# Chunked GRU over 128 steps, its states added to the input

A Trainium2 kernel in Tile, and a series of changes to it. Each change is traced through the code, then its result is given.

The kernel keeps the 64-row state on 128 partitions, the two 256-column halves stacked, and runs 128 unrolled steps. `slots[R]`, `slots[Z]`, `slots[H_]` and `slot_p` are regions of the PSUM tiles `rc` and `zp`; `seed` copies the input part of a gate from `G[t]` into the first three on ScalarE, and the PE then adds the recurrent products. The input parts come from `first` for step 0, from `plain` for steps 1 to 7 and afterwards from seven-product block batches, whose units `fill` issues into four `scratch` banks between the recurrent products and whose results `read_out` collects on ScalarE and VectorE. GpSimd combines the batch results into the `cp` tiles, which alternate between two one-slot tags, and adds each `h_new` to the `x` row in `xr` that a DMA later writes out. Dependences tracked on tiles and the release of their slots order the engines.

## The reference

~~~python
import numpy as np
import jax
import jax.numpy as jnp
def _softmax(x, axis=-1):
    return jax.nn.softmax(x, axis=axis)
def _gelu(x):
    return jax.nn.gelu(x, approximate=True)
def _silu(x):
    return jax.nn.silu(x)
def _sigmoid(x):
    return jax.nn.sigmoid(x)
def _layernorm(x, axis=-1, eps=1e-05):
    m = jnp.mean(x, axis=axis, keepdims=True)
    v = jnp.var(x, axis=axis, keepdims=True)
    return (x - m) / jnp.sqrt(v + eps)
def _scatter_add(tgt, idx, src, axis=0):
    return tgt.at[idx].add(src)
def _segment_sum(src, seg, n):
    return jax.ops.segment_sum(src, seg, n)
kernel_name = 'mk_cond_resid_d1_seqx_r2_fb1bed'
def setup_inputs(seed: int=0):
    np.random.seed(seed)
    _w = jnp.asarray
    def _rec_inputs():
        import jax
        import jax.numpy as jnp
        _rk = jax.random.key(seed)
        x = -0.000125 + 0.9999 * jax.random.normal(jax.random.fold_in(_rk, 1), (64, 128, 512), jnp.float32)
        _lenS = 128 - jax.random.randint(jax.random.fold_in(_rk, 7), (64,), 0, max(1, 128 // 4) + 1, jnp.int32)
        _lenS2 = 128 - jax.random.randint(jax.random.fold_in(_rk, 8), (64,), 0, max(1, 128 // 4) + 1, jnp.int32)
        cond_1024 = -0.00493535 + 1.00056 * jax.random.normal(jax.random.fold_in(_rk, 11), (64, 512), jnp.float32)
        return (x, cond_1024)
    x, cond_1024 = _rec_inputs()
    def _L0_cond_setup():
        import jax, jax.numpy as jnp
        import numpy as np
        INPUT_DIM = 512
        HIDDEN_DIM = 512
        CHUNK_SIZE = 4
        def _linear_params(key, fan_in, fan_out):
            kw, kb = jax.random.split(key)
            bound = 1.0 / np.sqrt(fan_in)
            W = jax.random.uniform(kw, (fan_in, fan_out), jnp.float32, -bound, bound)
            b = jax.random.uniform(kb, (fan_out,), jnp.float32, -bound, bound)
            return (W, b)
        def _gru_forward(x, h0, Wz, bz, Wr, br, Wh, bh, Wp, bp):
            B, T, D = x.shape
            t = jnp.arange(T)
            do_prop = ((t + 1) % CHUNK_SIZE == 0) & (t < T - 1)
            xs = jnp.transpose(x, (1, 0, 2))
            def step(h, inp):
                x_t, prop = inp
                comb = jnp.concatenate([x_t, h], axis=-1)
                z = jax.nn.sigmoid(comb @ Wz + bz)
                r = jax.nn.sigmoid(comb @ Wr + br)
                comb2 = jnp.concatenate([x_t, r * h], axis=-1)
                h_cand = jnp.tanh(comb2 @ Wh + bh)
                h_new = (1.0 - z) * h + z * h_cand
                h_next = jnp.where(prop, jnp.tanh(h_new @ Wp + bp), h_new)
                return (h_next, h_new)
            _, ys = jax.lax.scan(step, h0, (xs, do_prop))
            return jnp.transpose(ys, (1, 0, 2))
        key = jax.random.key(seed)
        ks = jax.random.split(key, 6)
        x = jax.random.normal(ks[0], (64, 256, INPUT_DIM), jnp.float32)
        h0 = jax.random.normal(ks[1], (64, HIDDEN_DIM), jnp.float32)
        Wz, bz = _linear_params(ks[2], INPUT_DIM + HIDDEN_DIM, HIDDEN_DIM)
        Wr, br = _linear_params(ks[3], INPUT_DIM + HIDDEN_DIM, HIDDEN_DIM)
        Wh, bh = _linear_params(ks[4], INPUT_DIM + HIDDEN_DIM, HIDDEN_DIM)
        Wp, bp = _linear_params(ks[5], HIDDEN_DIM, HIDDEN_DIM)
        return {'x': x, 'h0': h0, 'Wz': Wz, 'bz': bz, 'Wr': Wr, 'br': br, 'Wh': Wh, 'bh': bh, 'Wp': Wp, 'bp': bp}
    _L0_cond_all = _L0_cond_setup()
    _L0_cond_in = {k: v for k, v in _L0_cond_all.items() if k in ('Wz', 'bz', 'Wr', 'br', 'Wh', 'bh', 'Wp', 'bp')}
    del _L0_cond_all
    return {'x': x, 'cond_1024': cond_1024, 'L0_cond_Wz': _L0_cond_in['Wz'], 'L0_cond_bz': _L0_cond_in['bz'], 'L0_cond_Wr': _L0_cond_in['Wr'], 'L0_cond_br': _L0_cond_in['br'], 'L0_cond_Wh': _L0_cond_in['Wh'], 'L0_cond_bh': _L0_cond_in['bh'], 'L0_cond_Wp': _L0_cond_in['Wp'], 'L0_cond_bp': _L0_cond_in['bp']}
def reference(x, cond_1024, L0_cond_Wz, L0_cond_bz, L0_cond_Wr, L0_cond_br, L0_cond_Wh, L0_cond_bh, L0_cond_Wp, L0_cond_bp):
    import jax
    import jax.numpy as jnp
    def _L0_cond_ref(x, h0, Wz, bz, Wr, br, Wh, bh, Wp, bp):
        import jax, jax.numpy as jnp
        import numpy as np
        INPUT_DIM = 512
        HIDDEN_DIM = 512
        CHUNK_SIZE = 4
        def _linear_params(key, fan_in, fan_out):
            kw, kb = jax.random.split(key)
            bound = 1.0 / np.sqrt(fan_in)
            W = jax.random.uniform(kw, (fan_in, fan_out), jnp.float32, -bound, bound)
            b = jax.random.uniform(kb, (fan_out,), jnp.float32, -bound, bound)
            return (W, b)
        def _gru_forward(x, h0, Wz, bz, Wr, br, Wh, bh, Wp, bp):
            B, T, D = x.shape
            t = jnp.arange(T)
            do_prop = ((t + 1) % CHUNK_SIZE == 0) & (t < T - 1)
            xs = jnp.transpose(x, (1, 0, 2))
            def step(h, inp):
                x_t, prop = inp
                comb = jnp.concatenate([x_t, h], axis=-1)
                z = jax.nn.sigmoid(comb @ Wz + bz)
                r = jax.nn.sigmoid(comb @ Wr + br)
                comb2 = jnp.concatenate([x_t, r * h], axis=-1)
                h_cand = jnp.tanh(comb2 @ Wh + bh)
                h_new = (1.0 - z) * h + z * h_cand
                h_next = jnp.where(prop, jnp.tanh(h_new @ Wp + bp), h_new)
                return (h_next, h_new)
            _, ys = jax.lax.scan(step, h0, (xs, do_prop))
            return jnp.transpose(ys, (1, 0, 2))
        return _gru_forward(x, h0, Wz, bz, Wr, br, Wh, bh, Wp, bp)
    x = x + _L0_cond_ref(x, cond_1024, L0_cond_Wz, L0_cond_bz, L0_cond_Wr, L0_cond_br, L0_cond_Wh, L0_cond_bh, L0_cond_Wp, L0_cond_bp)
    return x
_drawn_inputs = setup_inputs
def setup_inputs(seed=0):
    import zlib
    import numpy as np
    out = dict(_drawn_inputs(seed))
    spreads = {}
    factors = {'L0_cond_bz': 28.431,
     'L0_cond_Wr': 23.515,
     'L0_cond_br': 64.0,
     'L0_cond_bh': 4.394,
     'L0_cond_bp': 7.723}
    for name, (base, spread) in spreads.items():
        noise = np.random.default_rng([zlib.crc32(name.encode()), seed]).standard_normal(out[name].shape)
        drawn = base * np.exp(spread * noise) if base else spread * noise
        out[name] = jnp.asarray(drawn.astype(out[name].dtype))
    for name, factor in factors.items():
        out[name] = (out[name] * factor).astype(out[name].dtype)
    return out
~~~

## The kernel

This version passes the check below.

~~~python
from contextlib import ExitStack
import concourse.bass as bass
import concourse.tile as tile
from concourse import mybir
from concourse.bass import ts
from concourse.masks import make_identity
from concourse._compat import with_exitstack
F32 = mybir.dt.float32
BF16 = mybir.dt.bfloat16
U16 = mybir.dt.uint16
AF = mybir.ActivationFunctionType
PSUM = bass.MemoryType.PSUM
@with_exitstack
def kernel_body(
    ctx: ExitStack,
    tc: tile.TileContext,
    x: bass.AP,
    h0: bass.AP,
    Wz: bass.AP,
    bz: bass.AP,
    Wr: bass.AP,
    br: bass.AP,
    Wh: bass.AP,
    bh: bass.AP,
    Wp: bass.AP,
    bp: bass.AP,
    out: bass.AP,
):
    nc = tc.nc
    B, T, D = x.shape
    H = h0.shape[1]
    P = 128
    S = 2
    N = H // S
    C = N // P
    K = D // P
    Q4 = 4
    CHUNK = 4
    FIRST = 2
    R, Z, H_ = range(3)
    assert B * S == P and D == H and T % 8 == 0
    const = ctx.enter_context(tc.tile_pool(name="const", bufs=1))
    xrp = ctx.enter_context(tc.tile_pool(name="xr", bufs=2))
    one = ctx.enter_context(tc.tile_pool(name="one", bufs=1))
    xtp = ctx.enter_context(tc.tile_pool(name="xt", bufs=2))
    mbp = ctx.enter_context(tc.tile_pool(name="mb", bufs=3))
    two = ctx.enter_context(tc.tile_pool(name="two", bufs=2))
    ps_c = ctx.enter_context(tc.tile_pool(name="ps_c", bufs=1, space=PSUM))
    ps_tr = ctx.enter_context(tc.tile_pool(name="ps_tr", bufs=2, space=PSUM))
    ctx.enter_context(tc.manual_schedule())
    ident = const.tile([P, P], F32, name="ident")
    make_identity(nc, ident)
    ones = const.tile([1, B], F32, name="ones")
    nc.gpsimd.memset(ones, 1.0)
    ident16 = const.tile([P, P], BF16, name="ident16")
    nc.vector.tensor_copy(ident16, ident)
    wx = const.tile([P, K, 3, H], F32, name="wx")
    wh = [const.tile([P, K, H], F32, name=f"wh_{i}") for i in range(3)]
    wp = const.tile([P, K, H], F32, name="wp")
    tw = {n: const.tile([P, S, S, 3, P], F32, name=f"tw_{n}") for n in (2, 3, 4)}
    tt = const.tile([P, 7, 3, S, 3, P // 2], F32, name="tt")
    gates_in = (Wr, Wz, Wh)
    bias_row = tt.rearrange("p a b c d e -> p (a b c d e)")[0:1, : 4 * H].rearrange(
        "p (i n) -> p i n", i=4
    )
    def load_x(tile_, t0, n, j=0):
        for s in range(S):
            nc.sync.dma_start(
                out=tile_[s * B : (s + 1) * B, j : j + n, :], in_=x[:, t0 : t0 + n, ts(s, N)]
            )
    def load_w(wt, w, k0, k1, eng):
        eng.dma_start(
            out=wt[:, k0:k1, :],
            in_=w[k0 * P : k1 * P, :].rearrange("(k p) n -> p k n", p=P),
        )
    xr = {}
    def new_xr(g):
        xr[g] = xrp.tile([P, Q4, N], F32, tag="xr", name=f"xr_{g}")
    for i, b in enumerate((br, bh, bz, bp)):
        nc.scalar.dma_start(out=bias_row[:, i, :], in_=b.rearrange("(o n) -> o n", o=1))
    h_init = two.tile([P, N], F32, tag="h", name="h_init")
    new_xr(0)
    load_x(xr[0], 0, 2)
    for i in range(3):
        for k in (0, 2):
            load_w(wx[:, :, i, :], gates_in[i], k, k + 2, nc.sync if k == 0 else nc.scalar)
        if i == 0:
            for s in range(S):
                nc.scalar.dma_start(out=h_init[s * B : (s + 1) * B, :], in_=h0[:, ts(s, N)])
    for i in range(3):
        for k in (0, 2):
            load_w(wh[i], gates_in[i][D:, :], k, k + 2, nc.sync)
        if i == 0:
            load_x(xr[0], 2, 2, 2)
    dummy = const.tile([1, 1], F32, name="dummy")
    nc.scalar.activation(dummy, ones[:, 0:1], AF.Sigmoid)
    new_xr(1)
    load_x(xr[1], 4, 4)
    early = {}
    for g in (2, 3):
        early[g] = mbp.tile([P, 2, 2, 3, P], F32, tag="mb", name=f"early_{g}").rearrange(
            "p a b c d -> p (a b c d)"
        )[:, : Q4 * N].rearrange("p (t n) -> p t n", t=Q4)
    load_x(early[2], 8, 4)
    load_w(wp, Wp, 0, 4, nc.sync)
    load_x(early[3], 12, 4)
    rc = ps_c.tile([P, 2, N], F32, name="rc")
    zp = ps_c.tile([P, 2, N], F32, name="zp")
    slots = (rc[:, 0, :], zp[:, 0, :], rc[:, 1, :])
    slot_p = zp[:, 1, :]
    scratch = [ps_c.tile([P, 2 * N], F32, name=f"scratch_{n}") for n in "qrax"]
    q_ps, r_ps, a_ps, x_ps = (
        s[:, : 6 * P // 2].rearrange("p (m g u) -> p m g u", m=2, g=3) for s in scratch
    )
    bias = const.tile([P, C, 4, P], F32, name="bias")
    def cut(ps):
        return ps.rearrange("p (c n) -> p c n", c=C)
    for a, ps in enumerate((rc, zp)):
        for s in range(S):
            nc.tensor.matmul(
                ps[s * B : (s + 1) * B, :, :],
                lhsT=ones,
                rhs=bias_row[:, 2 * a : 2 * a + 2, ts(s, N)],
                start=True,
                stop=True,
            )
    for i, ps in ((R, slots[R]), (H_, slots[H_]), (Z, slots[Z]), (3, slot_p)):
        nc.vector.tensor_copy(bias[:, :, i, :], cut(ps))
    bias0 = bias[:, 0, 0:3, :]
    bias_d = const.tile([P, 3, P], F32, name="bias_d")
    nc.gpsimd.tensor_sub(bias_d, bias[:, 1, 0:3, :], bias0)
    def products(ps, lhs, rhs, start=False):
        for s in range(S):
            nc.tensor.matmul(
                ps[s * B : (s + 1) * B],
                lhsT=lhs,
                rhs=rhs(s),
                start=start,
                stop=True,
                skip_group_check=True,
            )
    def product(ps, lT, w, k, start=False):
        s0, c0 = divmod(k, C)
        products(ps, lT[:, c0, ts(s0, B)], lambda s: w[:, k, ts(s, N)], start)
    ORDER = [s * C + c for c in range(C) for s in range(S)]
    def copy(eng, dst, src):
        (eng.copy if eng is nc.scalar else eng.tensor_copy)(dst, src)
    def turn(src, dst, c, name, eng):
        pt = ps_tr.tile([P, 2, P], BF16, tag="tr", name=f"{name}_ps{c}")
        for s in range(S):
            words = src[:, c * P + s * B : c * P + (s + 1) * B].bitcast(BF16)
            for w in range(2):
                nc.tensor.transpose(
                    pt[s * B : (s + 1) * B, w, :],
                    words.rearrange("p (n w) -> p w n", w=2)[:, w, :],
                    ident16,
                )
        copy(
            eng,
            dst[:, c, :].bitcast(U16).rearrange("p (n w) -> p n w", w=2),
            pt.bitcast(U16).rearrange("p w n -> p n w"),
        )
    def new_T(tag, name):
        return two.tile([P, C, P], F32, tag=tag, name=name)
    xT = {}
    xs = {}
    xw = {}
    xv = {}
    def new_xT(g):
        if g not in xT:
            xT[g] = xtp.tile([P, Q4, C, P], F32, tag="xT", name=f"xT_{g}")
    def turn_x(t, eng=nc.vector):
        g, i = divmod(t, Q4)
        new_xT(g)
        src = xr[g] if g < 2 else early[g]
        for c in range(C):
            turn(src[:, i, :], xT[g][:, i], c, f"xT_{t}", eng)
    def load_xs(g):
        if g * Q4 < T:
            xs[g] = one.tile([P, Q4, N], F32, tag="xs", name=f"xs_{g}")
            load_x(xs[g], g * Q4, Q4)
    def words_x(g, i):
        if g * Q4 >= T:
            return
        if g not in xw:
            xw[g] = one.tile([P, Q4, 2, N], U16, tag="xw", name=f"xw_{g}")
        nc.gpsimd.tensor_copy(
            xw[g][:, i], xs[g][:, i, :].bitcast(U16).rearrange("p (n w) -> p w n", w=2)
        )
    def planes_x(g):
        if g * Q4 >= T:
            return
        xv[g] = one.tile([P, Q4, 2, C, P], U16, tag="xv", name=f"xv_{g}")
        nc.sync.dma_start_transpose(
            out=xv[g].rearrange("p t w c n -> p (t w c) n"),
            in_=xw[g].rearrange("p t w n -> p (t w n)"),
        )
    def join_x(g, i):
        if g * Q4 >= T:
            return
        new_xT(g)
        nc.scalar.copy(
            xT[g][:, i].bitcast(U16).rearrange("p c (n w) -> p w c n", w=2), xv[g][:, i]
        )
    def outer(kb, nb, ka):
        return wx[:, ka * C + kb, :, :].rearrange("p g (s n u) -> p n s g u", s=S, n=C)[:, nb]
    OPERAND = {
        1: lambda ka: outer(0, 0, ka),
        2: lambda ka: outer(1, 0, ka),
        3: lambda ka: outer(1, 1, ka),
        4: lambda ka: tw[4][:, ka],
        5: lambda ka: outer(0, 1, ka),
        6: lambda ka: tw[2][:, ka],
        7: lambda ka: tw[3][:, ka],
    }
    def inner(i, ka, na):
        return OPERAND[i](ka)[:, :, :, ts(na, P // 2)]
    def factor(i, j):
        return {
            1: lambda: inner(i, 0, 0),
            2: lambda: inner(i, 1, 0),
            3: lambda: inner(i, 1, 1),
            4: lambda: tt[:, i - 1, 2],
            5: lambda: inner(i, 0, 1),
            6: lambda: tt[:, i - 1, 0],
            7: lambda: tt[:, i - 1, 1],
        }[j]()
    def sum_outer():
        for ka in range(S):
            nc.vector.tensor_sub(tw[3][:, ka], outer(1, 1, ka), outer(0, 1, ka))
            nc.vector.tensor_add(tw[2][:, ka], tw[3][:, ka], outer(0, 0, ka))
            nc.vector.tensor_sub(tw[4][:, ka], outer(1, 0, ka), tw[2][:, ka])
    def sum_outer_1():
        for ka in range(S):
            nc.vector.tensor_sub(outer(0, 1, ka), outer(0, 1, ka), outer(0, 0, ka))
    def sum_inner(i, eng):
        eng.tensor_sub(tt[:, i - 1, 1], inner(i, 1, 1), inner(i, 0, 1))
        eng.tensor_add(tt[:, i - 1, 0], tt[:, i - 1, 1], inner(i, 0, 0))
        eng.tensor_sub(tt[:, i - 1, 2], inner(i, 1, 0), tt[:, i - 1, 0])
    def sum_inner_1(i, eng):
        eng.tensor_sub(inner(i, 0, 1), inner(i, 0, 1), inner(i, 0, 0))
    sx = {}
    def four(dst, top, low):
        half = B
        left, right = (lambda v: v[..., :half]), (lambda v: v[..., half:])
        nc.gpsimd.tensor_add(dst[0], left(low), right(low))
        nc.gpsimd.tensor_sub(dst[1], dst[0], left(top))
        nc.gpsimd.tensor_sub(dst[2], left(top), left(low))
        nc.gpsimd.tensor_sub(dst[3], right(top), dst[1])
    def sum_raw12(g):
        v = xT[g]
        sx[g, 12] = one.tile([P, 4, C, B], F32, tag="s12r", name=f"s12r_{g}")
        four([sx[g, 12][:, n] for n in range(4)], v[:, 0], v[:, 1])
    def sum_raw4(g):
        v = xT[g]
        sx[g, 4] = one.tile([P, 4, B], F32, tag="s4r", name=f"s4r_{g}")
        four([sx[g, 4][:, n] for n in range(4)], v[:, 2, 1], v[:, 3, 1])
    def sum_s12(g):
        v = xT[g]
        o = sx[g, "o12"] = one.tile([P, 2, 2, P], F32, tag="o12", name=f"o12_{g}")
        nc.gpsimd.tensor_add(o[:, 0], v[:, 2:4, 0, :], v[:, 2:4, 1, :])
        nc.gpsimd.tensor_sub(o[:, 1], o[:, 0], v[:, 0:2, 0, :])
        s = sx[g, 56] = one.tile([P, 4, 2, B], F32, tag="s56", name=f"s56_{g}")
        four([s[:, n] for n in range(4)], o[:, :, 0], o[:, :, 1])
    def sum_s34(g):
        v = xT[g]
        o = sx[g, "o34"] = one.tile([P, 2, 2, P], F32, tag="o34", name=f"o34_{g}")
        nc.gpsimd.tensor_sub(o[:, 0], v[:, 0:2, 0, :], v[:, 2:4, 0, :])
        nc.gpsimd.tensor_sub(o[:, 1], v[:, 0:2, 1, :], sx[g, "o12"][:, 1])
        s = sx[g, 73] = one.tile([P, 4, 2, B], F32, tag="s73", name=f"s73_{g}")
        four([s[:, n] for n in range(4)], o[:, :, 0], o[:, :, 1])
    def lhs(g, i, j):
        if i in (1, 2):
            rows, s = (xT[g][:, 0, i - 1], xT[g][:, 1, i - 1]), lambda n: sx[g, 12][:, n, i - 1]
        elif i == 4:
            rows, s = (xT[g][:, 2, 1], xT[g][:, 3, 1]), lambda n: sx[g, 4][:, n]
        else:
            key, tab, n0 = {
                5: ("o12", 56, 0), 6: ("o12", 56, 1), 7: ("o34", 73, 0), 3: ("o34", 73, 1)
            }[i]
            o = sx[g, key][:, n0]
            rows, s = (o[:, 0], o[:, 1]), lambda n: sx[g, tab][:, n, n0]
        if j in (1, 2):
            return rows[0][:, ts(j - 1, B)]
        if j == 4:
            return rows[1][:, ts(1, B)]
        return s({5: 0, 6: 1, 7: 2, 3: 3}[j])
    cp = {}
    G = {}
    def new_cp(q):
        if q not in cp:
            cp[q] = one.tile([P, C, 2, 3, P], F32, tag=f"cp{q % 2}", name=f"cp_{q}")
            for b in range(2):
                G[2 * q + b] = cp[q][:, :, b]
    def seed(i, t):
        if t < T:
            nc.scalar.copy(cut(slots[i]), G[t][:, :, i, :])
    queue = []
    pending = []
    def fill(n):
        for _ in range(min(n, len(queue))):
            unit, end = queue.pop(0)
            unit()
            if end is not None:
                pending.append(end)
    def read_out():
        while pending:
            pending.pop(0)()
    def plain(t):
        first, second = scratch[:2] if t % 2 == 0 else scratch[2:]
        regions = (first[:, :N], first[:, N:], second[:, :N])
        g, i = divmod(t, Q4)
        def end():
            new_cp(t // 2)
            nc.vector.tensor_add(
                G[t][:, :, 0:2, :],
                first.rearrange("p (g c n) -> p c g n", g=2, c=C),
                bias[:, :, 0:2, :],
            )
            nc.vector.tensor_add(G[t][:, :, 2, :], cut(second[:, :N]), bias[:, :, 2, :])
        units = [
            lambda e=e, k=k: product(
                regions[e], xT[g][:, i], wx[:, :, e, :], k, k == ORDER[0] and e != Z
            )
            for e in range(3)
            for k in ORDER
        ]
        return [(u, None) for u in units[:-1]] + [(units[-1], end)]
    MB = {}
    def batch(n, ms):
        def region(ps, m):
            return ps[:, m].rearrange("p g u -> p (g u)")
        def unit(ps, m, j, start):
            g, i = ms[m]
            products(
                region(ps, m), lhs(g, i, j), lambda s: factor(i, j)[:, s], start and m == 0
            )
        def units(ps, j, start):
            return [lambda m=m: unit(ps, m, j, start) for m in range(2)]
        def blocks():
            return MB[n].rearrange("p m b g (a u) -> p m b a g u", a=2)
        def end_1():
            MB[n] = mbp.tile([P, 2, 2, 3, P], F32, tag="mb", name=f"mb_{ms[0][0]}_{ms[0][1]}")
            for m, (g, i) in enumerate(ms):
                M[g, i] = MB[n][:, m]
            T2[n] = one.tile([P, 2, 3, P // 2], F32, tag="cx", name=f"cx_{ms[0][0]}_{ms[0][1]}")
            q1 = one.tile([P, 2, 3, P // 2], F32, tag="cq", name=f"cq_{ms[0][0]}_{ms[0][1]}")
            nc.scalar.copy(T2[n], x_ps)
            nc.scalar.copy(q1, q_ps)
            nc.vector.tensor_add(T2[n], r_ps, T2[n])
            nc.vector.tensor_add(blocks()[:, :, 0, 0], a_ps, q1)
        def end_2():
            q2 = one.tile([P, 2, 3, P // 2], F32, tag="cq", name=f"cq2_{ms[0][0]}_{ms[0][1]}")
            nc.scalar.copy(q2, q_ps)
            nc.vector.tensor_add(blocks()[:, :, 0, 1], r_ps, q2)
            nc.vector.tensor_add(blocks()[:, :, 1, 0], x_ps, q2)
            nc.vector.tensor_add(blocks()[:, :, 1, 1], T2[n], q2)
        free = units(a_ps, 2, True)
        one_ = units(q_ps, 1, True) + units(r_ps, 5, True) + units(x_ps, 7, True)
        two_ = units(x_ps, 4, False) + units(q_ps, 6, False) + units(r_ps, 3, False)
        seq = [(u, None) for u in free + one_ + two_]
        seq[7] = (seq[7][0], end_1)
        seq[13] = (seq[13][0], end_2)
        return seq
    M = {}
    T2 = {}
    def batches(g):
        if g * Q4 >= T:
            return []
        ms = [(g, i) for i in (1, 2, 6, 5, 7, 3, 4)] + [(g + 1, i) for i in (1, 6, 2, 5, 3, 7, 4)]
        return sum((batch((g, n), ms[2 * n : 2 * n + 2]) for n in range(7)), [])
    def flat(v):
        return v.rearrange("p b g u -> p (b g u)")
    def add(dst, a, b):
        nc.gpsimd.tensor_add(dst, a, b)
    def with_bias(g, i, v):
        m = M[g, i].rearrange("p b g u -> p b (g u)")
        nc.gpsimd.tensor_add(
            m, m, v.rearrange("p g u -> p (g u)").unsqueeze(1).to_broadcast([P, 2, 3 * P])
        )
    def c_block(g, a, nb):
        new_cp(2 * g + a)
        return flat(cp[2 * g + a][:, nb])
    def m_(g, i):
        return flat(M[g, i])
    def outer_1(g):
        with_bias(g, 1, bias0)
    def outer_c11(g):
        add(c_block(g, 0, 0), m_(g, 1), m_(g, 2))
    def outer_u1(g):
        add(m_(g, 6), m_(g, 6), m_(g, 1))
    def outer_5(g):
        with_bias(g, 5, bias_d)
        add(c_block(g, 0, 1), m_(g, 6), m_(g, 5))
    def outer_c12(g):
        add(c_block(g, 0, 1), c_block(g, 0, 1), m_(g, 3))
    def outer_u2(g):
        add(m_(g, 7), m_(g, 7), m_(g, 6))
    def outer_c22(g):
        add(c_block(g, 1, 1), m_(g, 7), m_(g, 5))
    def outer_c21(g):
        add(c_block(g, 1, 0), m_(g, 7), m_(g, 4))
    PLACES = (
        (6, 8, 6), (2, 6), (6, 6), (2, 6), (6, 8, 6), (2, 6), (2, 6), (6, 8),
    )
    turn_x(0)
    turn_x(1)
    h = h_init
    hT = new_T("hT", "hT_init")
    first = [
        [lambda e=e, k=k: product(slots[e], xT[0][:, 0], wx[:, :, e, :], k) for k in ORDER]
        for e in range(3)
    ]
    second = plain(1)
    for e in range(3):
        queue.extend(second[4 * e : 4 * e + 4])
        for n in range(4):
            first[e][n]()
            fill(1)
        if e == 0:
            for c in range(C):
                turn(h, hT, c, "hT_init", nc.vector)
    read_out()
    sum_outer()
    for i in (1, 2, 3, 6, 7, 4):
        sum_inner(i, nc.gpsimd)
        if i > 3:
            sum_inner_1(i, nc.gpsimd)
    for t in range(T):
        g, j = divmod(t, Q4)
        prop = j == CHUNK - 1 and t < T - 1
        last = t == T - 1
        pair, u = divmod(t - 3, 8)
        even, odd = FIRST + 2 * pair, FIRST + 2 * pair + 1
        here = pair >= 0 and even * Q4 < T
        places = PLACES[u]
        if t < 3:
            queue.extend(plain(2 * t + 2) + plain(2 * t + 3))
            places = (12, 12)
        elif t == 3:
            queue.extend(batches(FIRST))
            places = (8, 8, 6)
        elif u == 7:
            queue.extend(batches(even + 2))
        for k in ORDER:
            product(slots[R], hT, wh[R], k)
        if t == 0:
            turn_x(2)
            turn_x(3)
        elif t == 1:
            turn_x(6)
            turn_x(7)
        elif t == 2:
            turn_x(10)
            turn_x(11)
        elif t in (3, 4):
            turn_x(2 * t + 6)
            turn_x(2 * t + 7)
        read_out()
        if u == 0 and pair >= 1:
            outer_u2(odd - 2)
        if t == 3:
            for i in (1, 2, 3):
                sum_inner_1(i, nc.vector)
        r = two.tile([P, N], F32, tag="r", name=f"r_{t}")
        rh = two.tile([P, N], F32, tag="rh", name=f"rh_{t}")
        for c in range(C):
            nc.scalar.activation(r[:, ts(c, P)], slots[R][:, ts(c, P)], AF.Sigmoid)
            nc.vector.tensor_mul(rh[:, ts(c, P)], r[:, ts(c, P)], h[:, ts(c, P)])
        seed(R, t + 1)
        for k in ORDER[: 2 if last else K]:
            product(slots[Z], hT, wh[Z], k)
        rhT = new_T("rhT", f"rhT_{t}")
        for c in range(C):
            turn(rh, rhT, c, f"rhT_{t}", nc.vector)
        if last:
            for k in ORDER[2:]:
                product(slots[Z], hT, wh[Z], k)
        z = two.tile([P, N], F32, tag="z", name=f"z_{t}")
        keep = two.tile([P, N], F32, tag="keep", name=f"keep_{t}")
        nc.scalar.activation(z, slots[Z], AF.Sigmoid)
        nc.scalar.activation(keep, slots[Z], AF.Sigmoid, scale=-1.0)
        nc.vector.tensor_mul(keep, keep, h)
        seed(Z, t + 1)
        if prop:
            nc.scalar.copy(cut(slot_p), bias[:, :, 3, :])
        if last:
            nc.gpsimd.tensor_add(xr[g][:, j, :], xr[g][:, j, :], keep)
        fill(places[0])
        for k in ORDER:
            product(slots[H_], rhT, wh[H_], k)
        read_out()
        if pair >= 0:
            for n in range(2):
                if u in (5, 6):
                    join_x(even + 2, 2 * (u - 5) + n)
                elif u in (1, 3) and pair >= 1:
                    join_x(odd, u - 1 + n)
        cand = two.tile([P, N], F32, tag="cand", name=f"cand_{t}")
        h_new = two.tile([P, N], F32, tag="h", name=f"h_{t}")
        for c in range(C):
            nc.scalar.activation(cand[:, ts(c, P)], slots[H_][:, ts(c, P)], AF.Tanh)
            nc.vector.tensor_mul(cand[:, ts(c, P)], cand[:, ts(c, P)], z[:, ts(c, P)])
            if last:
                o = xr[g][:, j, ts(c, P)]
                nc.vector.tensor_add(o, o, cand[:, ts(c, P)])
                continue
            nc.vector.tensor_add(h_new[:, ts(c, P)], cand[:, ts(c, P)], keep[:, ts(c, P)])
        seed(H_, t + 1)
        fill(places[1] - 3 if places[1] > 6 else 4)
        h = h_new
        if not last:
            hT = new_T("hT", f"hT_{t}")
            turn(h, hT, 0, f"hT_{t}", nc.vector)
            fill(1)
            turn(h, hT, 1, f"hT_{t}", nc.scalar)
        fill(2 if places[1] > 6 else 1)
        if t == 2:
            sum_outer_1()
        if t == 3:
            sum_inner(5, nc.vector)
            sum_inner_1(5, nc.vector)
        if prop:
            for k in ORDER:
                product(slot_p, hT, wp, k)
            read_out()
            h = two.tile([P, N], F32, tag="hprop", name=f"hprop_{t}")
            for c in range(C):
                nc.scalar.activation(h[:, ts(c, P)], slot_p[:, ts(c, P)], AF.Tanh)
            fill(places[2] - 2)
            hT = new_T("hT", f"hpT_{t}")
            for c in range(C):
                turn(h, hT, c, f"hpT_{t}", (nc.vector, nc.scalar)[c])
            fill(2)
        if t == 0:
            turn_x(4)
            turn_x(5)
        elif t == 1:
            turn_x(8)
            turn_x(9)
        if not last:
            nc.gpsimd.tensor_add(xr[g][:, j, :], xr[g][:, j, :], h_new)
        if pair >= 0:
            if u == 0 and pair >= 1:
                outer_c22(odd - 2)
                outer_c21(odd - 2)
            if here:
                if u == 0:
                    sum_s34(even)
                    outer_1(even)
                elif u == 1:
                    outer_c11(even)
                    sum_raw12(odd)
                elif u == 2:
                    outer_u1(even)
                    outer_5(even)
                    sum_raw4(even)
                elif u == 3:
                    outer_c12(even)
                    outer_u2(even)
                    outer_c22(even)
                    sum_s12(odd)
                elif u == 4:
                    outer_c21(even)
                    outer_1(odd)
                    sum_s34(odd)
                elif u == 5:
                    outer_u1(odd)
                    outer_c11(odd)
                    sum_raw4(odd)
                elif u == 7:
                    outer_5(odd)
                    outer_c12(odd)
        if u == 7 and pair >= -1 and (even + 2) * Q4 < T:
            sum_raw12(even + 2)
            sum_s12(even + 2)
        if pair >= 0:
            if u in (1, 2):
                for n in range(2):
                    words_x(even + 2, 2 * (u - 1) + n)
            if u in (5, 6):
                for n in range(2):
                    words_x(odd + 2, 2 * (u - 5) + n)
        n = 0
        if t >= T - CHUNK:
            n = {T - 2: 3, T - 1: 1}.get(t, 0)
        elif j == Q4 - 1:
            n = 4
        if n:
            for s in range(S):
                eng = nc.scalar if last and s else nc.sync
                eng.dma_start(
                    out=out[:, t - n + 1 : t + 1, ts(s, N)],
                    in_=xr[g][s * B : (s + 1) * B, j - n + 1 : j + 1, :],
                )
        if j == 1 and g >= 1 and (g + 1) * Q4 < T:
            new_xr(g + 1)
            load_x(xr[g + 1], (g + 1) * Q4, Q4)
        if t == 0:
            load_xs(4)
        if pair >= 0:
            if u == 3:
                planes_x(even + 2)
                load_xs(odd + 2)
            elif u == 6:
                planes_x(odd + 2)
                load_xs(even + 4)
_INS = [
    "x",
    "cond_1024",
    "L0_cond_Wz",
    "L0_cond_bz",
    "L0_cond_Wr",
    "L0_cond_br",
    "L0_cond_Wh",
    "L0_cond_bh",
    "L0_cond_Wp",
    "L0_cond_bp",
]
_OUTS = [((64, 128, 512), "float32")]
def kernel(**inputs):
    import numpy as _np
    import concourse.bacc as _bacc
    import concourse.tile as _tile
    from concourse import mybir as _mybir
    from concourse.bass_utils import run_bass_kernel_spmd as _run
    nc = _bacc.Bacc("TRN2", target_bir_lowering=False, num_devices=1)
    arrays, args = {}, []
    for name in _INS:
        a = _np.ascontiguousarray(inputs[name])
        arrays[f"in_{name}_dram"] = a
        args.append(nc.dram_tensor(f"in_{name}_dram", a.shape, _mybir.dt.from_np(a.dtype), kind="ExternalInput").ap())
    for i, (shape, dtype) in enumerate(_OUTS):
        dt = _mybir.dt.from_np(_np.dtype(dtype))
        args.append(nc.dram_tensor(f"out_{i}_dram", shape, dt, kind="ExternalOutput").ap())
    with _tile.TileContext(nc) as tc:
        kernel_body(tc, *args)
    r = _run(nc, [arrays], core_ids=[0])
    got = tuple(r.results[0][f"out_{i}_dram"] for i in range(len(_OUTS)))
    return got[0]
~~~

## The check

Each version is built for the chip and then run in the instruction-level simulator with its race detector on. The run must end, and the outputs must be finite and agree with the reference within bounds. A version can fail by a data race (a PSUM bank conflict among them), a semaphore race, a deadlock, NaN or inf, wrong values, a read of memory that it has not written, or a refusal by the build. The simulator fills memory that was never written with NaN and refuses most reads of bytes that still belong to an earlier tile. Tile gives a tile its slot at its first write; tiles of one tag take their slots in the order in which the code first writes them, while other ready work may be reordered; a deadlock over slots is found when the kernel is built.

## Change 1, to the kernel above

~~~diff
--- before.py
+++ after.py
@@ -479,8 +479,9 @@
         z = two.tile([P, N], F32, tag="z", name=f"z_{t}")
         keep = two.tile([P, N], F32, tag="keep", name=f"keep_{t}")
         nc.scalar.activation(z, slots[Z], AF.Sigmoid)
-        nc.scalar.activation(keep, slots[Z], AF.Sigmoid, scale=-1.0)
-        nc.vector.tensor_mul(keep, keep, h)
+        nc.scalar.activation(slots[Z], slots[Z], AF.Sigmoid, scale=-1.0)
+        nc.vector.tensor_mul(keep, slots[Z], h)
+        seed(R, t + 1)
         seed(Z, t + 1)
         if prop:
             nc.scalar.copy(cut(slot_p), bias[:, :, 3, :])
@@ -538,8 +539,6 @@
         elif t == 1:
             turn_x(8)
             turn_x(9)
-        if not last:
-            nc.gpsimd.tensor_add(xr[g][:, j, :], xr[g][:, j, :], h_new)
         if pair >= 0:
             if u == 0 and pair >= 1:
                 outer_c22(odd - 2)
~~~

The change writes the negated sigmoid of `slots[Z]` back in place, forms `keep` from it, seeds `slots[R]` again there, and deletes the `nc.gpsimd.tensor_add` of `h_new` into `xr`. Two things are to be checked: whether `slots[R]` receives no product of the next step between its two `seed(R, t + 1)` calls, and whether `xr[g][:, j, :]` holds `x` plus `h_new` when the output DMA reads it.

Both calls of `seed(R, t + 1)` copy `G[t + 1][:, :, R, :]` into `slots[R]` on ScalarE. Between them the PE writes the products of `wh[Z]` into `zp` and the turns of `rh` into `ps_tr` tiles. The products of step t + 1 into `slots[R]` stand at the head of the next iteration, so the second copy only rewrites the same numbers. This place holds.

`load_x` fills `xr[g]` with `x`. The deleted `nc.gpsimd.tensor_add(xr[g][:, j, :], xr[g][:, j, :], h_new)` served every step with `not last`. The adds that stay, of `keep` and of `cand` through `o`, are under `if last`, which is t = 127 alone.

At t = 3 the line `elif j == Q4 - 1:` gives n = 4, and the DMA sends rows 0 to 3 of `xr[0]` to `out[:, 0:4]`. Those rows hold `x` without `h_new`. The same happens for each later group, and at t = 126 for rows 124 to 126. Of 128 time steps, 127 leave without the state, beginning with step 0.

Verdict: it gives wrong values.

Result: the version gave wrong values.

~~~text
output 0 (64, 128, 512): relative error 2.265e-01 (under 2e-2 is asked for); farthest at (5, 0, 25): 0.8918063640594482 for -1.8490934371948242
~~~

## Change 2, to the kernel above

~~~diff
--- before.py
+++ after.py
@@ -354,7 +354,7 @@
             nc.scalar.copy(q2, q_ps)
             nc.vector.tensor_add(blocks()[:, :, 0, 1], r_ps, q2)
             nc.vector.tensor_add(blocks()[:, :, 1, 0], x_ps, q2)
-            nc.vector.tensor_add(blocks()[:, :, 1, 1], T2[n], q2)
+            nc.vector.tensor_add(blocks()[:, :, 1, 1], q_ps, T2[n])
         free = units(a_ps, 2, True)
         one_ = units(q_ps, 1, True) + units(r_ps, 5, True) + units(x_ps, 7, True)
         two_ = units(x_ps, 4, False) + units(q_ps, 6, False) + units(r_ps, 3, False)
~~~

In `end_2`, the last `tensor_add` of the batch now takes `q_ps` from PSUM and `T2[n]` as its operands in place of `T2[n]` and the SBUF copy `q2`. Two things are to be checked: whether `q_ps` still holds the finished sum copied to `q2` when that add reads it, and whether the add has at most one PSUM input, with both operands laid out alike.

In a batch, `q_ps` takes two units of j = 1 at `seq[2]` and `seq[3]` and two of j = 6 at `seq[10]` and `seq[11]`. `end_2` hangs on `seq[13]`, so both contributions are issued before it. Inside `end_2` the order is the copy into `q2`, the adds from `r_ps` and `x_ps`, then the changed add. None of these is a matmul, and units leave `queue` only in `fill`, which `end_2` does not call. The next unit that writes `q_ps` must wait for this read of it. The add therefore sees the numbers that went into `q2`.

`T2[n]` is an SBUF tile of pool `one`, so `q_ps` is the only PSUM input. The Trainium skill, "PSUM — Partial Sum Buffer", allows a VectorE instruction one such tensor. `q_ps` is cut as `p (m g u)` from 384 fp32 columns, giving [128, 2, 3, 64]; `T2[n]` is `[P, 2, 3, P // 2]`, the same; `blocks()[:, :, 1, 1]` has m, g, u left. The fp32 sum has the same two terms.

Verdict: it passes the check.

Result: the version passed the check.

## Change 3, on top of change 2

~~~diff
--- before.py
+++ after.py
@@ -479,8 +479,9 @@
         z = two.tile([P, N], F32, tag="z", name=f"z_{t}")
         keep = two.tile([P, N], F32, tag="keep", name=f"keep_{t}")
         nc.scalar.activation(z, slots[Z], AF.Sigmoid)
-        nc.scalar.activation(keep, slots[Z], AF.Sigmoid, scale=-1.0)
-        nc.vector.tensor_mul(keep, keep, h)
+        nc.scalar.activation(slots[Z], slots[Z], AF.Sigmoid, scale=-1.0)
+        nc.vector.tensor_mul(keep, slots[Z], h)
+        seed(R, t + 1)
         seed(Z, t + 1)
         if prop:
             nc.scalar.copy(cut(slot_p), bias[:, :, 3, :])
~~~

The change computes the negated sigmoid in place in `slots[Z]`, multiplies it by `h` into `keep`, and adds a second `seed(R, t + 1)` before `seed(Z, t + 1)`. Two things are to be checked: whether `z` and `keep` have both taken their values from `slots[Z]` before each overwrite of it, and whether no product of the next step reaches `slots[R]` before the second seed.

ScalarE first runs `nc.scalar.activation(z, slots[Z], AF.Sigmoid)` and after it the in-place activation with `scale=-1.0`; the second writes what the first reads, so it follows that read. VectorE's `tensor_mul(keep, slots[Z], h)` reads the written result, and `seed(Z, t + 1)`, which overwrites it, must wait for that read. `z` thus holds the sigmoid and `keep` the negated one times `h`. The multiply has one PSUM input, and the activation writes fp32 into PSUM, a 4-byte type.

In the loop the products into `slots[R]` stand only at the head of an iteration. After the first `seed(R, t + 1)` the PE works on `slots[Z]` and the `ps_tr` tiles; after the second on `scratch`, `slots[H_]`, `slot_p` and `ps_tr` again. Both seeds copy the same `G[t + 1]`, which `read_out` and the `outer_` calls do not touch between them.

The Trainium skill, "PSUM — Partial Sum Buffer", states that ScalarE writes leave the written-bits alone. The `start=True` bias matmuls set them over `rc` and `zp`, so the next products add onto the seeds.

Verdict: it passes the check.

Result: the version passed the check.

## Change 4, to the kernel above

~~~diff
--- before.py
+++ after.py
@@ -489,7 +489,8 @@
         fill(places[0])
         for k in ORDER:
             product(slots[H_], rhT, wh[H_], k)
-        read_out()
+        if t != 2:
+            read_out()
         if pair >= 0:
             for n in range(2):
                 if u in (5, 6):
~~~

The change skips the `read_out()` after the `slots[H_]` products at step 2, so that the end of `plain(6)` stays in `pending` until the next `read_out()`. Two things are to be checked: whether the `scratch` regions of `plain(6)` stay unwritten until that later call, and whether `cp_3` takes its slot after the last read of `cp_1` and is filled before `seed` reads `G[6]`.

At step 2 `fill(places[0])` issues twelve units, all of `plain(6)`, and its end goes to `pending`. Since 6 is even, its regions lie in `scratch[:2]`. The following `fill(9)`, `fill(1)` and `fill(2)` issue the twelve units of `plain(7)`, which is odd and writes `scratch[2:]`. Step 2 has j = 2, so `prop` is false, and the next `read_out()` is the one after the `slots[R]` products of step 3. The units of `batches(FIRST)` are queued there but first issued by the later `fill(8)`. The regions of `plain(6)` stay as they were.

`new_cp(3)` asks for tag `cp1`, one slot, which `cp_1` holds with `G[2]` and `G[3]`. The last read of `cp_1` is `seed(H_, 3)` near the end of step 2. The postponed end writes `cp_3` in step 3, after that read, so the slot comes free from work already issued.

`pending` is popped from the front, so both ends fill `cp_3` in step 3. `G[6]` is first read by `seed(R, 6)` in step 5, after that write.

Verdict: it passes the check.

Result: the version passed the check.

## Change 5, on top of change 2

~~~diff
--- before.py
+++ after.py
@@ -462,12 +462,11 @@
         if t == 3:
             for i in (1, 2, 3):
                 sum_inner_1(i, nc.vector)
-        r = two.tile([P, N], F32, tag="r", name=f"r_{t}")
         rh = two.tile([P, N], F32, tag="rh", name=f"rh_{t}")
         for c in range(C):
-            nc.scalar.activation(r[:, ts(c, P)], slots[R][:, ts(c, P)], AF.Sigmoid)
-            nc.vector.tensor_mul(rh[:, ts(c, P)], r[:, ts(c, P)], h[:, ts(c, P)])
-        seed(R, t + 1)
+            pr = slots[R][:, ts(c, P)]
+            nc.scalar.activation(pr, pr, AF.Sigmoid)
+            nc.vector.tensor_mul(rh[:, ts(c, P)], pr, h[:, ts(c, P)])
         for k in ORDER[: 2 if last else K]:
             product(slots[Z], hT, wh[Z], k)
         rhT = new_T("rhT", f"rhT_{t}")
@@ -538,8 +537,6 @@
         elif t == 1:
             turn_x(8)
             turn_x(9)
-        if not last:
-            nc.gpsimd.tensor_add(xr[g][:, j, :], xr[g][:, j, :], h_new)
         if pair >= 0:
             if u == 0 and pair >= 1:
                 outer_c22(odd - 2)
@@ -581,6 +578,8 @@
             if u in (5, 6):
                 for n in range(2):
                     words_x(odd + 2, 2 * (u - 5) + n)
+        if not last:
+            nc.gpsimd.tensor_add(xr[g][:, j, :], xr[g][:, j, :], h_new)
         n = 0
         if t >= T - CHUNK:
             n = {T - 2: 3, T - 1: 1}.get(t, 0)
~~~

The change computes the reset gate in place in `slots[R]`, deletes the `seed(R, t + 1)` that followed it, and moves the add of `h_new` into `xr` to just before the output DMA. Two things are to be checked: whether `slots[R]` holds the gate part of `G[t + 1]` when the next step's products accumulate onto it, and whether the moved add precedes every output DMA of its rows.

At step t the line `nc.scalar.activation(pr, pr, AF.Sigmoid)` overwrites both halves of `slots[R]` with the reset gate, and VectorE reads them into `rh`. The diff then drops `seed(R, t + 1)`. The seeds that stay, `seed(Z, t + 1)` and `seed(H_, t + 1)`, write `zp[:, 0, :]` and `rc[:, 1, :]`, while `slots[R]` is `rc[:, 0, :]`.

Step 0 is right, since the bias matmuls put the bias and `first` the products of `xT[0][:, 0]` there beforehand. At step 1 `product(slots[R], hT, wh[R], k)` runs with `start=False`; the bias matmuls with `start=True` left the written-bits of `rc` set, so the PE adds onto the gate of step 0. The pre-activation is r_0 plus the recurrent term, without the input and bias part held in `G[1]`. The wrong gate goes through `rh`, `rhT` and `slots[H_]` into `h_new`, and the output is wrong from step 1 on.

The moved add stands ahead of `n = 0` and the output DMA, which reads the `xr` rows it writes. That place holds.

Verdict: it gives wrong values.

Result: the version gave wrong values.

~~~text
output 0 (64, 128, 512): relative error 2.562e-02 (under 2e-2 is asked for); farthest at (8, 1, 224): -1.7846338748931885 for -1.450889229774475
~~~
